# A change to a kernel

A Trainium2 kernel in Tile for eight cores. Each change is traced through the code before it is run; then its result is given, and at the end why.

## The inputs

From the reference program:

~~~python
kernel_name = 'mk_seq_preln_d1_jaxref_r8_8492e7'
~~~

The reference program's inputs, by name, type and shape, before any split over the cores:

~~~text
L0_attn_x: bfloat16 [2, 1024, 128]
L0_attn_h_filter: bfloat16 [4, 128]
L0_attn_g_filter: bfloat16 [4, 128]
L0_attn_h_synth: bfloat16 [4, 128]
L0_attn_g_synth: bfloat16 [4, 128]
L0_attn_norm_gamma: bfloat16 [128]
L0_attn_norm_beta: bfloat16 [128]
L0_ffn_gate_w: bfloat16 [16, 128]
L0_ffn_up_w: bfloat16 [16, 512, 128]
L0_ffn_up_b: bfloat16 [16, 512]
L0_ffn_gw: bfloat16 [16, 512, 128]
L0_ffn_gb: bfloat16 [16, 512]
L0_ffn_down_w: bfloat16 [16, 128, 512]
L0_ffn_down_b: bfloat16 [16, 128]
L0_ffn_sh_gate_w: bfloat16 [256, 128]
L0_ffn_sh_up_w: bfloat16 [256, 128]
L0_ffn_sh_down_w: bfloat16 [128, 256]
~~~

## The kernel

This version passes the check below. Parts that the changes do not touch are left out, as marked.

~~~python
import concourse.bass as bass
from concourse import mybir
F32 = mybir.dt.float32
F16 = mybir.dt.float16
BF16 = mybir.dt.bfloat16
I32 = mybir.dt.int32
ALU = mybir.AluOpType
ACT = mybir.ActivationFunctionType
G8 = [list(range(8))]
LN_EPS = 1e-5
ATT_EPS = 1e-6
CAP = 256
WARM = dict(wa=8, wb=0, wd=0, we=1, wf=2, wg=2, wi=6, wk=5, wl=1, ws0=1, ws1=5, ws2=4, wq=0, wp=1)
NPASS = 3
BIG = 4096
def input_shard_spec():
    e8 = ("core_a", "core_b", "hbm")
    return {
        "L0_attn_x": ("core_a", None, None),
        "L0_ffn_up_w": (e8, None, None),
        "L0_ffn_up_b": (e8, None),
        "L0_ffn_gw": (e8, None, None),
        "L0_ffn_gb": (e8, None),
        "L0_ffn_down_w": (e8, None, None),
        "L0_ffn_down_b": (e8, None),
    }
def kernel(tc, ins, outs):
    nc = tc.nc
    with tc.manual_schedule():
        _body(tc, nc, ins, outs[0])
def _body(tc, nc, ins, out):
    V, S, P, T = nc.vector, nc.scalar, nc.gpsimd, nc.tensor
    x = ins["L0_attn_x"]
    ds = bass.ds
# ... lines 35 to 37 left out
        tc.psum_pool(name="ps", bufs=1) as pp,
    ):
        def ct(shape, dt, name):
            return cp.tile(shape, dt, name=name)
        def wt(shape, dt, name):
            return wp.tile(shape, dt, name=name)
        def ps1(shape, name, dt=F32):
            return pp.tile(shape, dt, name=name, tag="one", bufs=4)
# ... lines 46 to 48 left out
        V.memset(xh[:], 0.0)
        dz = ct([128, 512], BF16, "dz")
        V.memset(dz[:], 0.0)
        lgr = ct([128, 8, 256], F16, "lgr")
        V.memset(lgr[:], 0.0)
        def warm(key, full):
            n = full.shape[-1]
            for i in range(WARM.get(key, 0)):
                T.matmul(full, lhsT=dz[:, 0:128], rhs=dz[:, 0:n], start=True, stop=True)
        wat = ps1([128, 512], "wat")
        warm("wa", wat[:])
        nc.sync.dma_start(out=xt[:], in_=x2.rearrange("(q p j) c -> p q j c", q=4, j=2))
        nc.sync.dma_start(out=xh[0:8, 1:4, :], in_=x2[0:768, :].rearrange("(q r) c -> r q c", r=256)[248:256])
# ... lines 62 to 90 left out
        nc.sync.dma_start(out=shd[:], in_=ins["L0_ffn_sh_down_w"][:, :])
        def iota(shape, pattern, name, dt=F32, base=0, cm=0):
            t_ = ct(shape, dt, name)
            P.iota(t_[:], pattern=pattern, base=base, channel_multiplier=cm, allow_small_or_imprecise_dtypes=True)
            return t_
        irow = iota([128, 128], [[1, 128]], "irow")
        pcol = iota([128, 1], [[0, 1]], "pcol", cm=1)
        pi = iota([128, 2], [[0, 2]], "pi", dt=I32, cm=1)
# ... lines 99 to 103 left out
        pid = nc.partition_id()
        q = pid % 4
        b4 = pid // 4
        idh = ct([128, 128], F16, "idh")
        idb = ct([128, 128], BF16, "idb")
        V.tensor_scalar(out=idb[:], in0=irow[:], scalar1=pcol[:], scalar2=None, op0=ALU.is_equal)
        V.tensor_scalar(out=idh[:], in0=irow[:], scalar1=pcol[:], scalar2=None, op0=ALU.is_equal)
        pi8 = ct([128, 2], I32, "pi8")
        V.tensor_scalar(out=pi8[:, 0:1], in0=pi[:, 0:1], scalar1=3, scalar2=None, op0=ALU.logical_shift_right)
        V.tensor_scalar(out=pi8[:, 1:2], in0=pi[:, 0:1], scalar1=63, scalar2=None, op0=ALU.bitwise_and)
        pf8 = ct([128, 2], F32, "pf8")
        V.tensor_copy(pf8[:], pi8[:])
        onesh = ct([128, 512], F16, "onesh")
        P.memset(onesh[:], 1.0)
        msk1 = ct([128, 520], F32, "msk1")
        P.memset(msk1[:], 1.0)
# ... lines 120 to 134 left out
        V.memset(kvc[:, 9:10], 0.0)
        P.memset(db[:], 0.0)
        nc.sync.dma_start(out=db[0:1, :], in_=ins["L0_ffn_down_b"][:, :].rearrange("e d -> (e d)").unsqueeze(0))
        wall = ct([128, 48], F16, "wall")
        V.memset(wall[:], 0.0)
        hNa = ct([128, 8, 256], F16, "hNa")
        eoa = [ct([128, 8, 128], F16, "eoa%d" % i) for i in range(4)]
        posd = nc.dram_tensor("posd", [8, 4, 128], F16, kind="Internal")
        posd = posd[:, :, :]
        fall = ct([128, 8, 2, 128], BF16, "fall")
        kva = ct([128, 8, 10], F32, "kva")
        xo = xt[:, ds(q, 1), :, :].rearrange("p a j c -> p (a j) c")
        xhq = xh[:, ds(q, 1), :].rearrange("p a c -> p (a c)")
        mkw = ct([128, 136], F32, "mkw")
        P.tensor_copy(mkw[:], msk1[:, ds(q * 128, 136)])
        mk2 = ct([128, 67], F32, "mk2")
        P.tensor_copy(mk2[:], msk3[:, ds(q * 64, 67)])
        st1 = wt([128, 3, 6], F32, "st1")
        for j in range(2):
# ... lines 154 to 158 left out
        V.bn_stats(out=st1[0:64, 2, :], in_=xhq)
        V.bn_aggr(out=mv1[0:64, 2, :], in_=st1[0:64, 2, :])
# ... lines 161 to 165 left out
        D = ct([128, 18, 128], F16, "D")
# ... lines 167 to 177 left out
        P.tensor_scalar(out=D[:, 3, :], in0=idh[:], scalar1=fT[:, 3:4], scalar2=None, op0=ALU.mult)
        V.tensor_scalar(out=xnh[:], in0=xhq, scalar1=mv1[0:64, 2, 0:1], scalar2=rs1[0:64, 2:3], op0=ALU.subtract, op1=ALU.mult)
# ... lines 180 to 188 left out
        DH = [D[:, k, :] for k in range(4)]
        DG = [D[:, 4 + k, :] for k in range(4)]
        DHS = [D[:, 8 + k, :] for k in range(5)]
        DGS = [D[:, 13 + k, :] for k in range(5)]
# ... lines 193 to 199 left out
        V.tensor_tensor(out=fS[:, :, 3:5], in0=f2[:, :, 0:3:2], in1=f2[:, :, 1:4:2], op=ALU.add)
        V.tensor_tensor(out=fS[:, :, 1:2], in0=f2[:, :, 1:2], in1=f2[:, :, 2:3], op=ALU.add)
        V.tensor_copy(fS[:, :, 0:3:2], f2[:, :, 0:4:3])
        l1s = wt([128, 136], F16, "l1s")
        V.tensor_tensor(out=l1s[:], in0=l1p, in1=mkw[:], op=ALU.mult)
# ... lines 205 to 217 left out
        warm("wf", kvf[:])
        def mkD(i, eng):
            if eng is S:
                S.mul(D[:, 8 + i, :], idh[:], fS[:, i // 5, i % 5:i % 5 + 1])
            else:
                V.tensor_scalar(out=D[:, 8 + i, :], in0=idh[:], scalar1=fS[:, i // 5, i % 5:i % 5 + 1], scalar2=None, op0=ALU.mult)
# ... lines 224 to 229 left out
        qN = wt([64, 128], F16, "qN")
        V.scalar_tensor_tensor(out=qN[:], in0=exN[:], scalar=1.0, in1=reN[:], op0=ALU.min, op1=ALU.add)
        bmask = ct([128, 128], F32, "bmask")
        V.tensor_scalar(out=bmask[:], in0=i8[:].rearrange("p a b -> p (a b)"), scalar1=pf8[:, 0:1],
                        scalar2=1.0 / 256, op0=ALU.is_equal, op1=ALU.mult)
        T.matmul(kvp, lhsT=qN[:], rhs=vN[:, 0:129], start=True, stop=True)
        kvb = wt([128, 128], F32, "kvb")
        V.tensor_tensor(out=kvb[:], in0=kvp[:, 0:128], in1=bmask[:], op=ALU.mult)
        S.copy(kvc[:, 8:9], kvp[:, 128:129])
        V.tensor_reduce(out=kvc[:, 0:8], in_=kvb[:].rearrange("p (a b) -> p b a", b=8), axis=mybir.AxisListType.X, op=ALU.add)
        with (
            tc.collective(replica_groups=G8, shared_outs=[kva[:], lgr[0:2], lgr[2:4], hNa[:], eoa[0][:], eoa[1][:], eoa[2][:], eoa[3][:], posd, fall[:]], sems=12) as cc,
        ):
            s_kv, s_lh, s_ll, s_hN, s_pos, s_e0, s_e1, s_e2, s_e3, s_f0, s_f1, s_f2 = cc.sems
            s_eo = (s_e0, s_e1, s_e2, s_e3)
            cc.remote_dma_broadcast_einops(kva[:], kvc[:], remote_sem=s_kv, repeat="R p f -> S p R f")
            xob = wt([128, 2, 128], F32, "xob")
            P.tensor_tensor(out=xob[:], in0=xo, in1=bet[:].unsqueeze(1).broadcast_to([128, 2, 128]), op=ALU.add)
            zx = ct([128, 4, 9], F16, "zx")
            P.memset(zx[:], 0.0)
            rmask = ct([128, 4, 9], F16, "rmask")
            P.memset(rmask[:], 1.0)
            P.memset(rmask[:, :, 0:1], 0.0)
            hm = ct([128, 2, 128], F16, "hm")
            P.memset(hm[:], 0.0)
            P.memset(hm[0:64, 0, :], 1.0)
            P.memset(hm[64:128, 1, :], 1.0)
# ... lines 257 to 262 left out
            with tc.psum_pool(name="pw", bufs=1) as pw:
                gps = pw.tile([128, 32], BF16, name="gps", tag="w", bufs=2)
# ... lines 265 to 268 left out
                for k in range(4):
                    T.matmul(h2p[:], lhsT=DG[k], rhs=l1s[:, ds(k, 67, 2)], start=(k == 0), stop=(k == 3))
                T.transpose(gps[:, 0:16], gwr[:], idb[0:16, 0:16])
                T.transpose(gps[:, 16:32], brow[:], idb[0:16, 0:16])
                lwf = [ps1([128, 512], "lw%d" % i) for i in range(2)]
                lw = [f_[:, 0:65] for f_ in lwf]
                reT = wt([128, 67], F32, "reT")
                V.tensor_scalar(out=reT[:], in0=ltT[:], scalar1=0.0, scalar2=None, op0=ALU.max)
                exT = wt([128, 67], F32, "exT")
                S.activation(exT[:], ltT[:], ACT.Exp)
                wN = ct([128, 2], F16, "wN")
                V.tensor_copy(wN[:], gps[:, ds(pid * 2, 2)])
                V.tensor_copy(wall[:].rearrange("p (a b) -> p a b", b=16)[:, 0:3:2, :], gps[:, 0:16].unsqueeze(1).broadcast_to([128, 2, 16]))
                wsq = wt([128, 2], F16, "wsq")
                V.tensor_tensor(out=wsq[:], in0=wN[:], in1=wN[:], op=ALU.mult)
                nps = ps1([128, 1], "nps")
                for e in range(2):
                    T.matmul(nps[:], lhsT=wsq[:, e:e + 1].broadcast_to([128, 128]), rhs=onesh[:, 0:1], start=(e == 0), stop=(e == 1))
                bnd = wt([128, 1], F32, "bnd")
                warm("wg", lwf[0][:])
                qT = wt([128, 67], F16, "qT")
                V.scalar_tensor_tensor(out=qT[:], in0=exT[:], scalar=1.0, in1=reT[:], op0=ALU.min, op1=ALU.add)
                for i in (8, 9, 5, 6):
                    mkD(i, S)
# ... lines 293 to 301 left out
                def wtrans(dst, srcs, name):
                    pt_ = pw.tile([128, 512], BF16, name=name, tag="w", bufs=2)
                    for i, s_ in enumerate(srcs):
                        T.transpose(pt_[:, 128 * i:128 * i + 128], s_, idb[:])
                    S.copy(dst, pt_[:, 0:128 * len(srcs)])
                S.activation(bnd[:], nps[:], ACT.Ln, scale=128 * 1.05, bias=epst[:, 1:2])
                S.activation(bnd[:], bnd[:], ACT.Exp, scale=0.5)
                gsb = ct([128, 18], F32, "gsb")
                V.tensor_copy(gsb[:, 2:18], gps[:, 16:32])
                cc.wait_inc(s_kv, 16, acquire=[kva[:]])
                kvs = wt([128, 9], F32, "kvs")
                V.tensor_reduce(out=kvs[:], in_=kva[:, ds(b4 * 4, 4), 0:9].rearrange("p r f -> p f r"), axis=mybir.AxisListType.X, op=ALU.add)
                zm = wt([128, 128], F16, "zm")
                V.tensor_scalar(out=zm[:], in0=bmask[:], scalar1=kvs[:, 8:9], scalar2=None, op0=ALU.mult)
                kvm = wt([128, 128], F16, "kvm")
                V.scalar_tensor_tensor(out=kvm[:].rearrange("p (a b) -> p a b", b=8), in0=bmask[:].rearrange("p (a b) -> p a b", b=8), scalar=256.0,
                                       in1=kvs[:, 0:8].unsqueeze(1).broadcast_to([128, 16, 8]), op0=ALU.mult, op1=ALU.mult)
                lo = [pw.tile([128, 128], F32, name="lo%d" % i, tag="lo%d" % i, bufs=1) for i in range(2)]
                taps1 = (((3, 0), (4, 1)), ((0, 0), (1, 1), (2, 2)))
                for par in range(2):
                    for i, (c, o) in enumerate(taps1[par]):
                        T.matmul(lw[par], lhsT=DGS[c], rhs=h2s[:, o:o + 65], start=(i == 0), stop=False)
                den = ps1([128, 67], "den")
# ... lines 325 to 330 left out
                for par in range(2):
                    T.matmul(lo[par][:], lhsT=xnT[:, ds(8 + par, 128, 2)], rhs=idh[:], start=True, stop=False)
                    for c, o in taps0[par]:
                        T.matmul(lo[par][:], lhsT=h1s[:, o:o + 128], rhs=DGS[c], start=False, stop=False)
                rd = wt([128, 67], F32, "rd")
                S.activation(rd[:], den[:], ACT.Ln, bias=epst[:, 2:3])
                S.activation(rd[:], rd[:], ACT.Exp, scale=-1.0)
                at = wt([128, 67], F16, "at")
                S.preload_act_table_set("abs_reciprocal_sqrt_and_small")
                wtrans(shT[:], [shg[:, 0, :], shg[:, 1, :], shu[:, 0, :], shu[:, 1, :]], "shp")
                V.tensor_tensor(out=at[:], in0=num[:], in1=rd[:], op=ALU.mult)
                wtrans(shdT[:], [shd[:, 0:128], shd[:, 128:256]], "shdp")
                W0 = lambda: wtrans(gwT[:, 0, :], [gw[:, 0, t, :] for t in range(4)], "gwp0")
                W1 = lambda: wtrans(uwT[:, 0, :], [uw[:, 0, t, :] for t in range(4)], "uwp0")
                l1w = wt([128, 130], F16, "l1w")
                for par in range(2):
                    n_ = len(taps1[par])
                    for i, (c, o) in enumerate(taps1[par]):
                        T.matmul(lw[par], lhsT=DHS[c], rhs=at[:, o:o + 65], start=False, stop=(i == n_ - 1))
                    V.tensor_tensor(out=l1w[:].rearrange("c (i s) -> c s i", s=2)[:, par, :], in0=lw[par],
# ... lines 351 to 367 left out
                for j in range(2):
                    V.bn_aggr(out=mv2[:, j, :], in_=st2[:, j, :])
                    S.activation(rs2[:, j:j + 1], mv2[:, j, 1:2], ACT.Abs_reciprocal_sqrt, bias=epst[:, 0:1])
                for j in range(2):
                    V.scalar_tensor_tensor(out=ya[:, j, :], in0=lo[j][:], scalar=mv2[:, j, 0:1], in1=gam[:], op0=ALU.subtract, op1=ALU.mult)
                for j in range(2):
                    V.scalar_tensor_tensor(out=x1[:, j, :], in0=ya[:, j, :], scalar=rs2[:, j:j + 1], in1=xob[:, j, :], op0=ALU.mult, op1=ALU.add)
                W0()
                W1()
                lgf0 = ps1([128, 512], "lgown")
                warm("wi", lgf0[:])
                for j in range(2):
                    V.bn_stats(out=st3[:, j, :], in_=x1[:, j, :])
                for j in range(2):
                    V.bn_aggr(out=mv3[:, j, :], in_=st3[:, j, :])
                    S.activation(rs3[:, j:j + 1], mv3[:, j, 1:2], ACT.Abs_reciprocal_sqrt, bias=epst[:, 0:1])
                hps = [ps1([128, 128], "hps%d" % j, F16) for j in range(2)]
                for j in range(2):
                    V.tensor_scalar(out=h16[:, 128 * j:128 * j + 128], in0=x1[:, j, :], scalar1=mv3[:, j, 0:1], scalar2=rs3[:, j:j + 1],
                                    op0=ALU.subtract, op1=ALU.mult)
                    T.transpose(hps[j][:], h16[:, 128 * j:128 * j + 128], idh[:])
                S.copy(hT[:, 0:128], hps[0][:])
                V.tensor_copy(hT[:, 128:256], hps[1][:])
                lgo = lgf0[0:48, 0:256]
                T.matmul(lgo, lhsT=wall[:], rhs=hT[:], start=True, stop=True)
                lhi = wt([48, 256], F16, "lhi")
                llo = wt([48, 256], F16, "llo")
                S.copy(lhi[:], lgo)
                cc.remote_dma_broadcast_einops(lgr[0:2], lhi[0:16], remote_sem=s_lh, rearrange="R (S e) f -> S e R f")
                V.tensor_tensor(out=llo[32:48], in0=lgo[32:48], in1=lhi[32:48], op=ALU.subtract)
                cc.remote_dma_broadcast_einops(lgr[2:4], llo[32:48], remote_sem=s_ll, rearrange="R (S e) f -> S e R f")
                S.preload_act_table_set("silu_and_others")
                cc.remote_dma_broadcast_einops(hNa[:], h16[:], remote_sem=s_hN, repeat="R p f -> S p R f")
                lgf = ps1([128, 512], "lgn")
                warm("wk", lgf[:])
                sel = ct([128, 128], F16, "sel")
                V.tensor_scalar(out=pi8[:, 0:1], in0=pi[:, 0:1], scalar1=1, scalar2=None, op0=ALU.bitwise_and)
                podd = wt([128, 2], F32, "podd")
                V.tensor_scalar(out=sel[:], in0=irow[:], scalar1=64.0, scalar2=None, op0=ALU.is_ge)
                V.tensor_copy(podd[:, 0:1], pi8[:, 0:1])
                V.tensor_scalar(out=podd[:, 1:2], in0=pcol[:], scalar1=4.0, scalar2=None, op0=ALU.is_lt)
                V.tensor_scalar(out=sel[:], in0=sel[:], scalar1=podd[:, 0:1], scalar2=podd[:, 1:2], op0=ALU.is_equal, op1=ALU.mult)
                step = wt([128, NPASS], F32, "step")
                for i in range(NPASS):
                    V.tensor_scalar(out=step[:, i:i + 1], in0=bnd[:], scalar1=2.0 / 64 ** (i + 1), scalar2=None, op0=ALU.mult)
                kst = wt([128, NPASS], F32, "kst")
                V.tensor_scalar(out=kst[:], in0=step[:], scalar1=pf8[:, 1:2], scalar2=None, op0=ALU.mult)
                thr = wt([128, NPASS], F32, "thr")
                V.tensor_tensor(out=thr[:, 0:1], in0=kst[:, 0:1], in1=bnd[:], op=ALU.subtract)
                qn = wt([128, 3], F32, "qn")
                cfin = wt([128, 2], F32, "cfin")
                V.scalar_tensor_tensor(out=cfin[:, 0:1], in0=bnd[:], scalar=-1.0, in1=step[:, 0:1], op0=ALU.mult, op1=ALU.subtract)
                V.tensor_tensor(out=qn[:, 0:1], in0=cfin[:, 0:1], in1=kst[:, 1:2], op=ALU.add)
                V.tensor_tensor(out=cfin[:, 0:1], in0=cfin[:, 0:1], in1=step[:, 1:2], op=ALU.subtract)
                V.tensor_tensor(out=qn[:, 2:3], in0=cfin[:, 0:1], in1=kst[:, 2:3], op=ALU.add)
                V.tensor_tensor(out=cfin[:, 1:2], in0=cfin[:, 0:1], in1=step[:, 2:3], op=ALU.subtract)
                bhalf = ct([128, 128], F16, "bhalf")
                V.tensor_copy(bhalf[:].rearrange("p (e k) -> p e k", e=2), hm[:, :, 0:64])
                umat = ct([128, 128], F16, "umat")
                uimat = ct([128, 128], F16, "uimat")
                V.tensor_scalar(out=umat[:], in0=irow[:], scalar1=pcol[:], scalar2=None, op0=ALU.is_gt)
                V.tensor_scalar(out=uimat[:], in0=irow[:], scalar1=pcol[:], scalar2=None, op0=ALU.is_ge)
                ones_n = ct([128, 128], F16, "ones_n")
                P.memset(ones_n[:], -1.0)
                cbig = ct([128, 64], F16, "cbig")
# ... lines 433 to 435 left out
                ubig = ct([128, 128], F16, "ubig")
                P.tensor_tensor(out=ubig[:], in0=umat[:], in1=ibig[:], op=ALU.add)
                umat_n = ct([128, 128], F16, "umat_n")
                uimat_n = ct([128, 128], F16, "uimat_n")
                ubig_n = ct([128, 128], F16, "ubig_n")
                for dst_, src_ in ((umat_n, umat), (uimat_n, uimat), (ubig_n, ubig)):
                    P.tensor_scalar(out=dst_[:], in0=src_[:], scalar1=-1.0, scalar2=None, op0=ALU.mult)
                slot = ct([128, 2], F32, "slot")
                V.tensor_scalar(out=slot[:, 0:1], in0=pcol[:], scalar1=0.0, scalar2=None, op0=ALU.add)
                V.tensor_scalar(out=slot[:, 1:2], in0=pcol[:], scalar1=128.0, scalar2=None, op0=ALU.add)
            with tc.psum_pool(name="pl", bufs=1, reuse_waits="tile") as pl:
                def ps2(shape, name, dt=F32):
                    return pl.tile(shape, dt, name=name, tag="two", bufs=2)
                cc.wait_inc(s_lh, 16, acquire=[lgr[0:2]])
                cc.wait_inc(s_ll, 16, acquire=[lgr[2:4]])
                lgB = [ps2([128, 1024], "lgB%d" % i) for i in range(2)]
                for c in range(4):
                    T.matmul(lgB[c // 2][:, 512 * (c % 2):512 * (c % 2) + 512], lhsT=sel[:],
                             rhs=lgr[:, 2 * c:2 * c + 2, :].rearrange("p a b -> p (a b)"), start=True, stop=True)
                lgn = lgf[:, 0:32].rearrange("p (a b) -> p a b", b=2)
                warm("wl", lgf[:])
                for r in range(8):
                    for par in range(2):
                        T.matmul(lgn[:, 2 * r + par, :], lhsT=lgr[:, r, 128 * par:128 * par + 128], rhs=sel[:, 0:128:64], start=True, stop=True)
                lgs = wt([128, 2, 2, 8], F32, "lgs")
                jkD = wt([128, 1024], F16, "jkD")
                jkA = wt([128, 1024], F16, "jkA")
                cnt = wt([128, 2, NPASS], F32, "cnt")
                flg = wt([128, NPASS], F16, "flg")
                acc = wt([128, 2, 2, 2], F32, "acc")
                lohi = wt([128, 2, 2], F32, "lohi")
                nns, nnes = [], []
                for i in range(NPASS):
                    V.tensor_scalar(out=jkD[:], in0=lgB[0][:], scalar1=thr[:, i:i + 1], scalar2=CAP - 512.0 - 1024.0, op0=ALU.is_lt, op1=ALU.add,
                                    accum_out=cnt[:, 0, i:i + 1])
                    S.activation(jkA[:], lgB[1][:], ACT.Sign, scale=-1.0, bias=thr[:, i:i + 1], accum_out=cnt[:, 1, i:i + 1])
                    pt_ = ps1([128, 512], "wsp%d" % i, BF16)
                    for t in range(4):
                        T.transpose(pt_[:, 128 * t:128 * t + 128], uw[:, 1, t, :] if i == 0 else dw[:, i - 1, 128 * t:128 * t + 128], idb[:])
                    S.copy((uwT[:, 1, :], dwT[:, 0, :], dwT[:, 1, :])[i], pt_[:])
                    V.scalar_tensor_tensor(out=flg[:, i:i + 1], in0=cnt[:, 1, i:i + 1], scalar=-0.5, in1=cnt[:, 0, i:i + 1],
                                           op0=ALU.mult, op1=ALU.is_ge)
                    if i == 0:
                        V.tensor_copy(lgs[:].rearrange("p a e r -> p r a e"), lgn.rearrange("p (r a) e -> p r a e", a=2))
                    else:
                        if i == 1:
                            V.scalar_tensor_tensor(out=qn[:, 1:2], in0=nns[-1], scalar=step[:, 0:1], in1=qn[:, 2:3], op0=ALU.mult, op1=ALU.add)
                        prev = cfin[:].unsqueeze(2).broadcast_to([128, 2, 2]) if i == 1 else acc[:, 0]
                        V.scalar_tensor_tensor(out=acc[:, i - 1], in0=nnes[-1].unsqueeze(1).broadcast_to([128, 2, 2]), scalar=step[:, i - 1:i], in1=prev, op0=ALU.mult, op1=ALU.add)
                    if i + 1 < NPASS:
                        nnf = ps1([128, 512], "nn%d" % i)
                        nn = nnf[:, 0:1]
                        nns.append(nn)
                        warm("ws%d" % i, nnf[:])
                        T.matmul(nn, lhsT=bhalf[:], rhs=flg[:, i:i + 1], start=True, stop=True)
                    nnef = ps1([128, 512], "nne%d" % i)
                    nne = nnef[:, 0:2]
                    nnes.append(nne)
                    if i + 1 == NPASS:
                        warm("ws2", nnef[:])
                    for e in range(2):
                        T.matmul(nne[:, e:e + 1], lhsT=hm[:, e, :], rhs=flg[:, i:i + 1], start=True, stop=True)
                    if i + 1 < NPASS:
                        V.scalar_tensor_tensor(out=thr[:, i + 1:i + 2], in0=nn, scalar=step[:, i:i + 1], in1=qn[:, i:i + 1], op0=ALU.mult, op1=ALU.add)
                    else:
                        V.scalar_tensor_tensor(out=lohi[:], in0=nne.unsqueeze(1).broadcast_to([128, 2, 2]), scalar=step[:, i:i + 1], in1=acc[:, 1],
                                               op0=ALU.mult, op1=ALU.add)
                mk = wt([128, 2, 2, 2, 8], F16, "mk")
                for i in range(2):
                    V.tensor_tensor(out=mk[:, :, i], in0=lgs[:], in1=lohi[:, i, :].unsqueeze(1).unsqueeze(3).broadcast_to([128, 2, 2, 8]), op=ALU.is_ge)
                mkf = mk[:].rearrange("p a h e r -> p a (h e) r")
                V.tensor_tensor(out=zx[:, :, 1:9], in0=mk[:, 0].rearrange("p h e r -> p (h e) r"), in1=mk[:, 1].rearrange("p h e r -> p (h e) r"), op=ALU.add)
                xs = wt([128, 4, 9], F16, "xs")
                V.tensor_tensor_scan(out=xs[:].rearrange("p e k -> p (e k)"), data0=rmask[:].rearrange("p e k -> p (e k)"),
# ... lines 510 to 544 left out
                cols = [[None] * 16, [None] * 16]
                def pool_cols(e, j0, n):
                    for j in range(j0, j0 + n):
                        pm1 = ct([128, 256], F16, "pm%d_%d" % (e, j))
                        P.tensor_scalar(out=pm1[:], in0=itab[:], scalar1=posf[:, e, j - 14:j - 13], scalar2=None, op0=ALU.is_equal)
                        cols[e][j] = pm1[:]
# ... lines 551 to 558 left out
                cc.remote_dma_broadcast_einops(posd, posT[:], remote_sem=s_pos, rearrange="R (S g) p -> S R g p")
                cc.wait_inc(s_pos, 16, acquire=[posd])
                posB = ct([128, 2, 8, 2, 128], F16, "posB")
                for e in range(2):
                    nc.sync.dma_start(out=posB[:, e].rearrange("k r a p -> k r (a p)"),
                                      in_=posd[:, 2 * e:2 * e + 2, :].rearrange("r a p -> r (a p)").unsqueeze(0).broadcast_to([128, 8, 256]))
            with tc.psum_pool(name="pg", bufs=1, reuse_waits="tile") as pg:
                cc.wait_inc(s_hN, 16, acquire=[hNa[:]])
                def onehots(e, j0, n):
                    pm = ct([128, 256, n], F16, "pm%d_%d" % (e, j0))
                    V.tensor_tensor(out=pm[:], in0=(itab2 if n == 2 else itab4)[:], in1=pose[:, e, j0:j0 + n].unsqueeze(1).broadcast_to([128, 256, n]), op=ALU.is_equal)
                    for j in range(n):
                        cols[e][j0 + j] = pm[:, :, j]
# ... lines 572 to 578 left out
                P.tensor_tensor(out=sac[:], in0=ssu[:], in1=ssl[:], op=ALU.mult)
                def gather(e, xg, js, last=15):
                    for j in js:
                        par, r = j // 8, j % 8
                        T.matmul(xg, lhsT=hNa[:, r, 128 * par:128 * par + 128], rhs=cols[e][j], start=(j == 0), stop=(j == last))
# ... lines 584 to 587 left out
                gu = [[], []]
                def score(e):
                    lsp = ps1([128, 2], "lsp%d" % e)
                    for h in range(2):
                        T.matmul(lsp[:, h:h + 1], lhsT=xin[e][:, 128 * h:128 * h + 128], rhs=wN[:, e:e + 1], start=True, stop=True)
                    S.activation(sc[e][:], lsp[:], ACT.Tanh, scale=0.5)
                    V.tensor_scalar(out=sc[e][:], in0=sc[e][:], scalar1=0.5, scalar2=0.5, op0=ALU.mult, op1=ALU.add)
                def gate_up(e):
                    for t2 in range(2):
                        for wT in (gwT, uwT):
                            g_ = pg.tile([128, 512], F32, name="gu%d%d" % (e, len(gu[e])), tag="g", bufs=4)
                            for i in range(2):
                                t = 2 * t2 + i
                                T.matmul(g_[:, 256 * i:256 * i + 256], lhsT=wT[:, e, 128 * t:128 * t + 128], rhs=xin[e][:], start=True, stop=True)
                            gu[e].append(g_)
                def act(e):
                    for t in range(4):
                        sl = wt([128, 256], F16, "sl%d%d" % (e, t))
                        c = slice(256 * (t % 2), 256 * (t % 2) + 256)
                        S.activation(sl[:], gu[e][2 * (t // 2)][:, c], ACT.Silu, bias=gsb[:, 2 + 4 * e + t:3 + 4 * e + t])
                        ac = wt([128, 256], F16, "ac%d%d" % (e, t))
                        V.scalar_tensor_tensor(out=ac[:], in0=gu[e][2 * (t // 2) + 1][:, c], scalar=gsb[:, 10 + 4 * e + t:11 + 4 * e + t],
                                               in1=sl[:], op0=ALU.add, op1=ALU.mult)
                        acts[e].append(ac)
                def down(e, mid=None):
                    ep = [ps1([128, 128], "ep%d%d" % (e, h)) for h in range(2)]
                    for h in range(2):
# ... lines 615 to 624 left out
                pt = ct([128, 2, 2, 8, 2, 128], F16, "pt")
                def tokrows(e, h):
                    V.tensor_scalar(out=pt[:, h, e].rearrange("p a b c -> p (a b c)"), in0=posB[:, e].rearrange("p a b c -> p (a b c)"),
                                    scalar1=slot[:, h:h + 1], scalar2=None, op0=ALU.is_equal)
# ... lines 629 to 644 left out
                fo = [wt([128, 128], BF16, "fo%d" % i) for i in range(2)]
                def combine(i, par, rs=range(8)):
                    e, h = i // 2, i % 2
                    for R in rs:
                        T.matmul(fin[par][:], lhsT=pt[:, h, e, R, par, :], rhs=eoa[i][:, R, :], start=False, stop=(i == 3 and R == 7))
                def arrived(i):
                    cc.wait_inc(s_eo[i], 16, acquire=[eoa[i][:]])
                for par in range(2):
                    for t in range(2):
# ... lines 654 to 675 left out
                for h in range(2):
                    cc.remote_dma_broadcast_einops(fall[halves[h], :, 1, :], fo[1][halves[h], :], remote_sem=(s_f1, s_f2)[h], repeat="R p f -> S p R f")
                cc.wait_inc(s_f0, 16, acquire=[fall[:, :, 0, :]])
                for h in range(2):
                    cc.wait_inc((s_f1, s_f2)[h], 16, acquire=[fall[halves[h], :, 1, :]])
                    nc.sync.dma_start(out=outp[halves[h]], in_=fall[halves[h]].rearrange("p r a f -> p r (a f)"))
~~~

## The check

Each version is built for the chip and then run in the instruction-level simulator with its race detector on. The run must end, and the outputs must be finite and agree with the reference within bounds. A version can fail by a data race, a semaphore race, a deadlock, NaN or inf, wrong values, a read of memory that it has not written, or a refusal by the build. The simulator fills memory that was never written with NaN and refuses most reads of bytes that still belong to an earlier tile. Tile gives a tile its slot at its first write; tiles of one tag take their slots in the order in which the code first writes them, while other ready work may be reordered; a deadlock over slots is found when the kernel is built. The race detector takes semaphore waits and drains, with what follows from them, as order. Queue order serves between TensorE's matmuls and transposes, except in the row-tile case below; on another engine it does not order a compute instruction's write after an earlier compute instruction's read, whatever the distance. It also counts as data races, when nothing orders them, two engines on one PSUM bank and 32-partition quadrant, reads included; two matmuls from different row tiles of one tiling mode into one bank and quadrant; and two Pool instructions in which different Q7 cores both read or both write the same 16 partitions, the cores being counted from each operand's start partition. A wait on an engine's compute instruction covers its earlier compute instructions. Most reads of SBUF or PSUM bytes last written under another tensor's name are refused, padding included.

## Change 1, to the kernel above

~~~diff
--- before.py
+++ after.py
@@ -10,7 +10,7 @@
 LN_EPS = 1e-5
 ATT_EPS = 1e-6
 CAP = 256
-WARM = dict(wa=8, wb=0, wd=0, we=1, wf=2, wg=2, wi=6, wk=5, wl=1, ws0=1, ws1=5, ws2=4, wq=0, wp=1)
+WARM = dict(wa=8, wb=0, wd=0, we=1, wf=2, wg=2, wi=6, wk=4, wl=1, ws0=1, ws1=5, ws2=4, wq=0, wp=1)
 NPASS = 3
 BIG = 4096
 def input_shard_spec():
@@ -49,8 +49,6 @@
         V.memset(xh[:], 0.0)
         dz = ct([128, 512], BF16, "dz")
         V.memset(dz[:], 0.0)
-        lgr = ct([128, 8, 256], F16, "lgr")
-        V.memset(lgr[:], 0.0)
         def warm(key, full):
             n = full.shape[-1]
             for i in range(WARM.get(key, 0)):
@@ -113,6 +111,11 @@
         V.tensor_scalar(out=pi8[:, 1:2], in0=pi[:, 0:1], scalar1=63, scalar2=None, op0=ALU.bitwise_and)
         pf8 = ct([128, 2], F32, "pf8")
         V.tensor_copy(pf8[:], pi8[:])
+        cst = [2.0 / 64 ** (i + 1) for i in range(NPASS)]
+        base = [-1.0, -1.0 - cst[0], -1.0 - cst[0] - cst[1], -1.0 - cst[0] - cst[1] - cst[2]]
+        ctab = ct([128, 8], F32, "ctab")
+        for i, (a_, b_) in enumerate([(0.0, c_) for c_ in cst] + [(cst[1], base[1]), (cst[2], base[2]), (0.0, base[2]), (0.0, base[3]), (cst[0], base[0])]):
+            P.tensor_scalar(out=ctab[:, i:i + 1], in0=pf8[:, 1:2], scalar1=a_, scalar2=b_, op0=ALU.mult, op1=ALU.add)
         onesh = ct([128, 512], F16, "onesh")
         P.memset(onesh[:], 1.0)
         msk1 = ct([128, 520], F32, "msk1")
@@ -135,14 +138,14 @@
         V.memset(kvc[:, 9:10], 0.0)
         P.memset(db[:], 0.0)
         nc.sync.dma_start(out=db[0:1, :], in_=ins["L0_ffn_down_b"][:, :].rearrange("e d -> (e d)").unsqueeze(0))
-        wall = ct([128, 48], F16, "wall")
-        V.memset(wall[:], 0.0)
+        hTa = ct([128, 8, 256], F16, "hTa")
         hNa = ct([128, 8, 256], F16, "hNa")
         eoa = [ct([128, 8, 128], F16, "eoa%d" % i) for i in range(4)]
         posd = nc.dram_tensor("posd", [8, 4, 128], F16, kind="Internal")
         posd = posd[:, :, :]
         fall = ct([128, 8, 2, 128], BF16, "fall")
         kva = ct([128, 8, 10], F32, "kva")
+        cntr = ct([128, 8, 1], F32, "cntr")
         xo = xt[:, ds(q, 1), :, :].rearrange("p a j c -> p (a j) c")
         xhq = xh[:, ds(q, 1), :].rearrange("p a c -> p (a c)")
         mkw = ct([128, 136], F32, "mkw")
@@ -238,9 +241,9 @@
         S.copy(kvc[:, 8:9], kvp[:, 128:129])
         V.tensor_reduce(out=kvc[:, 0:8], in_=kvb[:].rearrange("p (a b) -> p b a", b=8), axis=mybir.AxisListType.X, op=ALU.add)
         with (
-            tc.collective(replica_groups=G8, shared_outs=[kva[:], lgr[0:2], lgr[2:4], hNa[:], eoa[0][:], eoa[1][:], eoa[2][:], eoa[3][:], posd, fall[:]], sems=12) as cc,
+            tc.collective(replica_groups=G8, shared_outs=[kva[:], cntr[:], hTa[:], hNa[:], eoa[0][:], eoa[1][:], eoa[2][:], eoa[3][:], posd, fall[:]], sems=12) as cc,
         ):
-            s_kv, s_lh, s_ll, s_hN, s_pos, s_e0, s_e1, s_e2, s_e3, s_f0, s_f1, s_f2 = cc.sems
+            s_kv, s_hT, s_ct, s_hN, s_pos, s_e0, s_e1, s_e2, s_e3, s_f0, s_f1, s_f2 = cc.sems
             s_eo = (s_e0, s_e1, s_e2, s_e3)
             cc.remote_dma_broadcast_einops(kva[:], kvc[:], remote_sem=s_kv, repeat="R p f -> S p R f")
             xob = wt([128, 2, 128], F32, "xob")
@@ -276,15 +279,14 @@
                 V.tensor_scalar(out=reT[:], in0=ltT[:], scalar1=0.0, scalar2=None, op0=ALU.max)
                 exT = wt([128, 67], F32, "exT")
                 S.activation(exT[:], ltT[:], ACT.Exp)
-                wN = ct([128, 2], F16, "wN")
-                V.tensor_copy(wN[:], gps[:, ds(pid * 2, 2)])
-                V.tensor_copy(wall[:].rearrange("p (a b) -> p a b", b=16)[:, 0:3:2, :], gps[:, 0:16].unsqueeze(1).broadcast_to([128, 2, 16]))
-                wsq = wt([128, 2], F16, "wsq")
-                V.tensor_tensor(out=wsq[:], in0=wN[:], in1=wN[:], op=ALU.mult)
-                nps = ps1([128, 1], "nps")
+                w16 = ct([128, 16], F16, "w16")
+                V.tensor_copy(w16[:], gps[:, 0:16])
+                wsq = wt([128, 16], F16, "wsq")
+                V.tensor_tensor(out=wsq[:], in0=w16[:], in1=w16[:], op=ALU.mult)
+                nps = ps1([128, 8], "nps")
                 for e in range(2):
-                    T.matmul(nps[:], lhsT=wsq[:, e:e + 1].broadcast_to([128, 128]), rhs=onesh[:, 0:1], start=(e == 0), stop=(e == 1))
-                bnd = wt([128, 1], F32, "bnd")
+                    T.matmul(nps[:], lhsT=onesh[:, 0:128], rhs=wsq[:, e:16:2], start=(e == 0), stop=(e == 1))
+                bnd = wt([128, 8], F32, "bnd")
                 warm("wg", lwf[0][:])
                 qT = wt([128, 67], F16, "qT")
                 V.scalar_tensor_tensor(out=qT[:], in0=exT[:], scalar=1.0, in1=reT[:], op0=ALU.min, op1=ALU.add)
@@ -308,6 +310,8 @@
                 S.activation(bnd[:], bnd[:], ACT.Exp, scale=0.5)
                 gsb = ct([128, 18], F32, "gsb")
                 V.tensor_copy(gsb[:, 2:18], gps[:, 16:32])
+                wN = ct([128, 2], F16, "wN")
+                V.tensor_copy(wN[:], gps[:, ds(pid * 2, 2)])
                 cc.wait_inc(s_kv, 16, acquire=[kva[:]])
                 kvs = wt([128, 9], F32, "kvs")
                 V.tensor_reduce(out=kvs[:], in_=kva[:, ds(b4 * 4, 4), 0:9].rearrange("p r f -> p f r"), axis=mybir.AxisListType.X, op=ALU.add)
@@ -339,6 +343,18 @@
                 S.preload_act_table_set("abs_reciprocal_sqrt_and_small")
                 wtrans(shT[:], [shg[:, 0, :], shg[:, 1, :], shu[:, 0, :], shu[:, 1, :]], "shp")
                 V.tensor_tensor(out=at[:], in0=num[:], in1=rd[:], op=ALU.mult)
+                thr8 = wt([128, 8], F32, "thr8")
+                V.tensor_scalar(out=thr8[:], in0=bnd[:], scalar1=ctab[:, 7:8], scalar2=None, op0=ALU.mult)
+                srch = wt([128, 8], F32, "srch")
+                V.tensor_scalar(out=srch[:], in0=ctab[:], scalar1=bnd[:, ds(pid, 1)], scalar2=None, op0=ALU.mult)
+                step = srch[:, 0:3]
+                q0, q2 = srch[:, 3:4], srch[:, 4:5]
+                cfin = srch[:, 5:7]
+                q1 = wt([128, 1], F32, "q1")
+                thr = wt([128, NPASS], F32, "thr")
+                fac = wt([128, 8], F32, "fac")
+                V.memset(fac[:], 1.0)
+                V.memset(fac[:, 1:8:2], 0.5)
                 wtrans(shdT[:], [shd[:, 0:128], shd[:, 128:256]], "shdp")
                 W0 = lambda: wtrans(gwT[:, 0, :], [gw[:, 0, t, :] for t in range(4)], "gwp0")
                 W1 = lambda: wtrans(uwT[:, 0, :], [uw[:, 0, t, :] for t in range(4)], "uwp0")
@@ -374,8 +390,8 @@
                     V.scalar_tensor_tensor(out=x1[:, j, :], in0=ya[:, j, :], scalar=rs2[:, j:j + 1], in1=xob[:, j, :], op0=ALU.mult, op1=ALU.add)
                 W0()
                 W1()
-                lgf0 = ps1([128, 512], "lgown")
-                warm("wi", lgf0[:])
+                lgf = ps1([128, 512], "lgn")
+                warm("wi", lgf[:])
                 for j in range(2):
                     V.bn_stats(out=st3[:, j, :], in_=x1[:, j, :])
                 for j in range(2):
@@ -388,45 +404,32 @@
                     T.transpose(hps[j][:], h16[:, 128 * j:128 * j + 128], idh[:])
                 S.copy(hT[:, 0:128], hps[0][:])
                 V.tensor_copy(hT[:, 128:256], hps[1][:])
-                lgo = lgf0[0:48, 0:256]
-                T.matmul(lgo, lhsT=wall[:], rhs=hT[:], start=True, stop=True)
-                lhi = wt([48, 256], F16, "lhi")
-                llo = wt([48, 256], F16, "llo")
-                S.copy(lhi[:], lgo)
-                cc.remote_dma_broadcast_einops(lgr[0:2], lhi[0:16], remote_sem=s_lh, rearrange="R (S e) f -> S e R f")
-                V.tensor_tensor(out=llo[32:48], in0=lgo[32:48], in1=lhi[32:48], op=ALU.subtract)
-                cc.remote_dma_broadcast_einops(lgr[2:4], llo[32:48], remote_sem=s_ll, rearrange="R (S e) f -> S e R f")
+                cc.remote_dma_broadcast_einops(hTa[:], hT[:], remote_sem=s_hT, repeat="R p f -> S p R f")
+            with tc.psum_pool(name="pl", bufs=1, reuse_waits="tile") as pl:
+                def ps2(shape, name, dt=F32):
+                    return pl.tile(shape, dt, name=name, tag="two", bufs=2)
+                lgL = [ps2([128, 1024], "lgL%d" % i) for i in range(2)]
+                jkD = wt([128, 1024], F16, "jkD")
+                jkA = wt([128, 1024], F16, "jkA")
+                cn8 = wt([128, 8, 1], F32, "cn8")
+                for c in range(8):
+                    lg_ = lgL[c % 2][:, 256 * (c // 2):256 * (c // 2) + 256]
+                    T.matmul(lg_, lhsT=w16[:, 2 * c:2 * c + 2].unsqueeze(2).broadcast_to([128, 2, 64]), rhs=hT[:], start=True, stop=True)
+                for c in range(0, 8, 2):
+                    c0 = 256 * (c // 2)
+                    V.tensor_scalar(out=jkD[:, c0:c0 + 256], in0=lgL[0][:, c0:c0 + 256], scalar1=thr8[:, c:c + 1], scalar2=-0.5, op0=ALU.is_lt, op1=ALU.add,
+                                    accum_out=cn8[:, c, :])
+                    S.activation(jkA[:, c0:c0 + 256], lgL[1][:, c0:c0 + 256], ACT.Sign, scale=-1.0, bias=thr8[:, c + 1:c + 2], accum_out=cn8[:, c + 1, :])
+                cc.remote_dma_broadcast_einops(cntr[:], cn8[:], remote_sem=s_ct, rearrange="R p S f -> S p R f")
                 S.preload_act_table_set("silu_and_others")
                 cc.remote_dma_broadcast_einops(hNa[:], h16[:], remote_sem=s_hN, repeat="R p f -> S p R f")
-                lgf = ps1([128, 512], "lgn")
                 warm("wk", lgf[:])
-                sel = ct([128, 128], F16, "sel")
-                V.tensor_scalar(out=pi8[:, 0:1], in0=pi[:, 0:1], scalar1=1, scalar2=None, op0=ALU.bitwise_and)
-                podd = wt([128, 2], F32, "podd")
-                V.tensor_scalar(out=sel[:], in0=irow[:], scalar1=64.0, scalar2=None, op0=ALU.is_ge)
-                V.tensor_copy(podd[:, 0:1], pi8[:, 0:1])
-                V.tensor_scalar(out=podd[:, 1:2], in0=pcol[:], scalar1=4.0, scalar2=None, op0=ALU.is_lt)
-                V.tensor_scalar(out=sel[:], in0=sel[:], scalar1=podd[:, 0:1], scalar2=podd[:, 1:2], op0=ALU.is_equal, op1=ALU.mult)
-                step = wt([128, NPASS], F32, "step")
-                for i in range(NPASS):
-                    V.tensor_scalar(out=step[:, i:i + 1], in0=bnd[:], scalar1=2.0 / 64 ** (i + 1), scalar2=None, op0=ALU.mult)
-                kst = wt([128, NPASS], F32, "kst")
-                V.tensor_scalar(out=kst[:], in0=step[:], scalar1=pf8[:, 1:2], scalar2=None, op0=ALU.mult)
-                thr = wt([128, NPASS], F32, "thr")
-                V.tensor_tensor(out=thr[:, 0:1], in0=kst[:, 0:1], in1=bnd[:], op=ALU.subtract)
-                qn = wt([128, 3], F32, "qn")
-                cfin = wt([128, 2], F32, "cfin")
-                V.scalar_tensor_tensor(out=cfin[:, 0:1], in0=bnd[:], scalar=-1.0, in1=step[:, 0:1], op0=ALU.mult, op1=ALU.subtract)
-                V.tensor_tensor(out=qn[:, 0:1], in0=cfin[:, 0:1], in1=kst[:, 1:2], op=ALU.add)
-                V.tensor_tensor(out=cfin[:, 0:1], in0=cfin[:, 0:1], in1=step[:, 1:2], op=ALU.subtract)
-                V.tensor_tensor(out=qn[:, 2:3], in0=cfin[:, 0:1], in1=kst[:, 2:3], op=ALU.add)
-                V.tensor_tensor(out=cfin[:, 1:2], in0=cfin[:, 0:1], in1=step[:, 2:3], op=ALU.subtract)
                 bhalf = ct([128, 128], F16, "bhalf")
-                V.tensor_copy(bhalf[:].rearrange("p (e k) -> p e k", e=2), hm[:, :, 0:64])
+                P.tensor_copy(bhalf[:].rearrange("p (e k) -> p e k", e=2), hm[:, :, 0:64])
                 umat = ct([128, 128], F16, "umat")
                 uimat = ct([128, 128], F16, "uimat")
-                V.tensor_scalar(out=umat[:], in0=irow[:], scalar1=pcol[:], scalar2=None, op0=ALU.is_gt)
-                V.tensor_scalar(out=uimat[:], in0=irow[:], scalar1=pcol[:], scalar2=None, op0=ALU.is_ge)
+                P.tensor_scalar(out=umat[:], in0=irow[:], scalar1=pcol[:], scalar2=None, op0=ALU.is_gt)
+                P.tensor_scalar(out=uimat[:], in0=irow[:], scalar1=pcol[:], scalar2=None, op0=ALU.is_ge)
                 ones_n = ct([128, 128], F16, "ones_n")
                 P.memset(ones_n[:], -1.0)
                 cbig = ct([128, 64], F16, "cbig")
@@ -441,46 +444,47 @@
                 for dst_, src_ in ((umat_n, umat), (uimat_n, uimat), (ubig_n, ubig)):
                     P.tensor_scalar(out=dst_[:], in0=src_[:], scalar1=-1.0, scalar2=None, op0=ALU.mult)
                 slot = ct([128, 2], F32, "slot")
-                V.tensor_scalar(out=slot[:, 0:1], in0=pcol[:], scalar1=0.0, scalar2=None, op0=ALU.add)
-                V.tensor_scalar(out=slot[:, 1:2], in0=pcol[:], scalar1=128.0, scalar2=None, op0=ALU.add)
-            with tc.psum_pool(name="pl", bufs=1, reuse_waits="tile") as pl:
-                def ps2(shape, name, dt=F32):
-                    return pl.tile(shape, dt, name=name, tag="two", bufs=2)
-                cc.wait_inc(s_lh, 16, acquire=[lgr[0:2]])
-                cc.wait_inc(s_ll, 16, acquire=[lgr[2:4]])
+                P.tensor_scalar(out=slot[:, 0:1], in0=pcol[:], scalar1=0.0, scalar2=None, op0=ALU.add)
+                P.tensor_scalar(out=slot[:, 1:2], in0=pcol[:], scalar1=128.0, scalar2=None, op0=ALU.add)
+                cc.wait_inc(s_hT, 16, acquire=[hTa[:]])
+                wB = wN[:].unsqueeze(2).broadcast_to([128, 2, 64])
                 lgB = [ps2([128, 1024], "lgB%d" % i) for i in range(2)]
                 for c in range(4):
-                    T.matmul(lgB[c // 2][:, 512 * (c % 2):512 * (c % 2) + 512], lhsT=sel[:],
-                             rhs=lgr[:, 2 * c:2 * c + 2, :].rearrange("p a b -> p (a b)"), start=True, stop=True)
+                    T.matmul(lgB[c // 2][:, 512 * (c % 2):512 * (c % 2) + 512], lhsT=wB,
+                             rhs=hTa[:, 2 * c:2 * c + 2, :].rearrange("p a b -> p (a b)"), start=True, stop=True)
                 lgn = lgf[:, 0:32].rearrange("p (a b) -> p a b", b=2)
-                warm("wl", lgf[:])
                 for r in range(8):
                     for par in range(2):
-                        T.matmul(lgn[:, 2 * r + par, :], lhsT=lgr[:, r, 128 * par:128 * par + 128], rhs=sel[:, 0:128:64], start=True, stop=True)
+                        T.matmul(lgn[:, 2 * r + par, :], lhsT=hTa[:, r, 128 * par:128 * par + 128], rhs=wN[:], start=True, stop=True)
                 lgs = wt([128, 2, 2, 8], F32, "lgs")
-                jkD = wt([128, 1024], F16, "jkD")
-                jkA = wt([128, 1024], F16, "jkA")
                 cnt = wt([128, 2, NPASS], F32, "cnt")
                 flg = wt([128, NPASS], F16, "flg")
                 acc = wt([128, 2, 2, 2], F32, "acc")
                 lohi = wt([128, 2, 2], F32, "lohi")
                 nns, nnes = [], []
                 for i in range(NPASS):
-                    V.tensor_scalar(out=jkD[:], in0=lgB[0][:], scalar1=thr[:, i:i + 1], scalar2=CAP - 512.0 - 1024.0, op0=ALU.is_lt, op1=ALU.add,
-                                    accum_out=cnt[:, 0, i:i + 1])
-                    S.activation(jkA[:], lgB[1][:], ACT.Sign, scale=-1.0, bias=thr[:, i:i + 1], accum_out=cnt[:, 1, i:i + 1])
+                    if i > 0:
+                        V.tensor_scalar(out=jkD[:], in0=lgB[0][:], scalar1=thr[:, i:i + 1], scalar2=CAP - 512.0 - 1024.0, op0=ALU.is_lt, op1=ALU.add,
+                                        accum_out=cnt[:, 0, i:i + 1])
+                        S.activation(jkA[:], lgB[1][:], ACT.Sign, scale=-1.0, bias=thr[:, i:i + 1], accum_out=cnt[:, 1, i:i + 1])
                     pt_ = ps1([128, 512], "wsp%d" % i, BF16)
                     for t in range(4):
                         T.transpose(pt_[:, 128 * t:128 * t + 128], uw[:, 1, t, :] if i == 0 else dw[:, i - 1, 128 * t:128 * t + 128], idb[:])
                     S.copy((uwT[:, 1, :], dwT[:, 0, :], dwT[:, 1, :])[i], pt_[:])
-                    V.scalar_tensor_tensor(out=flg[:, i:i + 1], in0=cnt[:, 1, i:i + 1], scalar=-0.5, in1=cnt[:, 0, i:i + 1],
-                                           op0=ALU.mult, op1=ALU.is_ge)
+                    if i == 0:
+                        cc.wait_inc(s_ct, 16, acquire=[cntr[:]])
+                        csum = wt([128, 1], F32, "csum")
+                        V.tensor_reduce(out=csum[:], in_=cntr[:].rearrange("p r f -> p f r"), axis=mybir.AxisListType.X, op=ALU.add)
+                        V.tensor_scalar(out=flg[:, 0:1], in0=csum[:], scalar1=fac[:, ds(pid, 1)], scalar2=1024.0 - CAP, op0=ALU.mult, op1=ALU.is_le)
+                    else:
+                        V.scalar_tensor_tensor(out=flg[:, i:i + 1], in0=cnt[:, 1, i:i + 1], scalar=-0.5, in1=cnt[:, 0, i:i + 1],
+                                               op0=ALU.mult, op1=ALU.is_ge)
                     if i == 0:
                         V.tensor_copy(lgs[:].rearrange("p a e r -> p r a e"), lgn.rearrange("p (r a) e -> p r a e", a=2))
                     else:
                         if i == 1:
-                            V.scalar_tensor_tensor(out=qn[:, 1:2], in0=nns[-1], scalar=step[:, 0:1], in1=qn[:, 2:3], op0=ALU.mult, op1=ALU.add)
-                        prev = cfin[:].unsqueeze(2).broadcast_to([128, 2, 2]) if i == 1 else acc[:, 0]
+                            V.scalar_tensor_tensor(out=q1[:], in0=nns[-1], scalar=step[:, 0:1], in1=q2, op0=ALU.mult, op1=ALU.add)
+                        prev = cfin.unsqueeze(2).broadcast_to([128, 2, 2]) if i == 1 else acc[:, 0]
                         V.scalar_tensor_tensor(out=acc[:, i - 1], in0=nnes[-1].unsqueeze(1).broadcast_to([128, 2, 2]), scalar=step[:, i - 1:i], in1=prev, op0=ALU.mult, op1=ALU.add)
                     if i + 1 < NPASS:
                         nnf = ps1([128, 512], "nn%d" % i)
@@ -496,7 +500,7 @@
                     for e in range(2):
                         T.matmul(nne[:, e:e + 1], lhsT=hm[:, e, :], rhs=flg[:, i:i + 1], start=True, stop=True)
                     if i + 1 < NPASS:
-                        V.scalar_tensor_tensor(out=thr[:, i + 1:i + 2], in0=nn, scalar=step[:, i:i + 1], in1=qn[:, i:i + 1], op0=ALU.mult, op1=ALU.add)
+                        V.scalar_tensor_tensor(out=thr[:, i + 1:i + 2], in0=nn, scalar=step[:, i:i + 1], in1=(q0, q1[:])[i], op0=ALU.mult, op1=ALU.add)
                     else:
                         V.scalar_tensor_tensor(out=lohi[:], in0=nne.unsqueeze(1).broadcast_to([128, 2, 2]), scalar=step[:, i:i + 1], in1=acc[:, 1],
                                                op0=ALU.mult, op1=ALU.add)
~~~

### Trace

1. Hunks in order.
 - `WARM`: `wk` 5→4.
 - `lgr` and its memset go.
 - New `cst`, `base`, `ctab` [128,8] F32, eight columns written by Pool.
 - `wall` goes; `hTa` [128,8,256] F16 and `cntr` [128,8,1] F32 arrive.
 - `shared_outs` and the names of 12 semaphores change: `s_hT`, `s_ct` replace `s_lh`, `s_ll`.
 - `w16`, `wsq` [128,16], `nps` and `bnd` [128,8] replace the two-column forms.
 - The `wN` copy moves after the `gsb` copy.
 - New `thr8`, `srch`, `q1`, `fac`; `thr` moves up.
 - `lgf` ("lgn", tag "one") takes the place of `lgown`.
 - The `lgo`/`lhi`/`llo` block and its two broadcasts go; `hT` is broadcast, and `pl` opens earlier.
 - `lgL` (tag "two"), `cn8` and the `cntr` broadcast are added.
 - `sel`, `podd`, `kst`, `qn` go; some constants move from Vector to Pool.
 - `lgB`/`lgn` matmuls read `hTa`.
 - Pass 0 takes its flag from `csum`; the two next-threshold forms are renamed.

2. `ctab`: columns are a·k + b with k = `pf8[:,1]` = p & 63. cst = 1/32, 1/2048, 1/131072. Columns 0–2 are the steps. Column 3 is k·cst1 − 1 − cst0, which equals the old `qn[:,0]` divided by bnd. Column 4 matches the old `qn[:,2]`, 5 and 6 the old `cfin`, and 7 is k·cst0 − 1, the old first `thr`. All eight columns are written before `thr8` and `srch` read them. The coefficients agree.

3. `nps`: are eight columns right? For e = 0, `wsq[:, 0:16:2]` gives 8 columns, and e = 1 gives the other 8, accumulated into the same 8. Column r is the squared norm of rank r's two experts, summed over partitions by `onesh[:, 0:128]`. `bnd[:, ds(pid,1)]` is then the old bnd. Both operands are written before use, and `onesh` is filled near the top.

4. `wN` moved: `gps` is a tag "w" tile with bufs=2 in `pw`. The `wtrans` calls that follow at "shp" and "shdp" come after the moved copy, and the neighbouring `gsb` copy already reads `gps` at that point. The slot is therefore still held. `wN` is first read by the `lgn` and `lgB` matmuls, later.

5. Tag "one", four slots: is there a cycle through `lgf`, which now lives longer? Its first write is `warm("wi", lgf[:])`. Then come hps0, hps1, wsp0, which fill four slots at most with it, and nn0 is the next. nn0 needs one released slot. hps0 and hps1 are read by `S.copy` and `V.tensor_copy` into `hT`, long before, and the `lgs` copy out of `lgn` also precedes the nn0 warm. No cycle is visible.

6. Tag "two", two slots of 4 KiB, two banks each. `lgL0`, `lgL1` take them; `lgB0`, `lgB1` reuse them after the `cn8` reads. Those reads wait for the `lgL` matmuls, which wait for `hT`, `w16` and the closed `pw` tiles. `ps` takes four banks and `pl` four, a total of eight. Vector reads only `lgL[0]`, Scalar only `lgL[1]`, in separate banks. All eight matmuls precede the reads in the text, so Tile orders same-bank pairs. In the matmuls, c = 0 goes to `lgL0` columns 0–255, c = 3 to `lgL1` 256–511, c = 7 to `lgL1` 768–1023; none crosses a 512-column bank, the limit that the Trainium skill's PSUM page sets for one matmul.

7. Weights: `w16[:, 2c:2c+2]` broadcast [128,2,64] gives M = 128 with row e·64 + k. That matches `hm` halves and k = p & 63. Stride-0 stationary operands were already in use in `wsq`'s old form, with one free dim; two free dims are element steps along the partition, which the ISA operand form holds.

8. Collectives: `hTa` is written by the broadcast and read after `cc.wait_inc(s_hT, 16, acquire=[hTa[:]])`. `cn8` is sent as "R p S f -> S p R f", so core S gets `cntr[:, R]` = rank R's count for S's experts. `cn8` columns 0–7 are all written (even by Vector, odd by Scalar). The wait on `s_ct` precedes the reduce. Twelve names match sems=12.

9. What does the Vector accumulator hold? The kept line for passes 1 and 2 has `scalar2=CAP - 512.0 - 1024.0` = −1280 over 1024 elements. Let L0 and L1 count the elements below thr in the two halves. The Scalar sum is 2·L1 − 1024, and −0.5 times it is 512 − L1. The flag asks 512 − L1 ≥ cnt0. For 2048 tokens and CAP = 256 the right test is L0 + L1 ≤ 1792, so cnt0 must be L0 − 1280. That holds only if scalar2 enters once, as the seed of the add reduction. If it entered per element, cnt0 would be L0 − 1310720, every flag would be 1, and the search in the passing code would always run to the top.

10. Pass 0 now: `scalar2=-0.5, op0=ALU.is_lt, op1=ALU.add` over 256 elements. With step 9's meaning an even column is L − 0.5. An odd column is the Sign sum 2L − 256. `fac` is 1 for even pid and 0.5 for odd, and the test is `csum*fac <= 1024.0 - CAP` = 768.

11. Odd core: the sum is 2·Ltot − 2048, halved Ltot − 1024, so the test is Ltot ≤ 1792, correct. Even core: the sum over 8 ranks is Ltot − 4, so the test is Ltot ≤ 772. The constants fit only a per-element −0.5, which would give Ltot − 1024; step 9's line rules that out.

12. Effect on an even core: pass 0 counts thresholds with Ltot ≤ 772 instead of 1792. bnd is about 11.6 norms of the weight vectors, one coarse step about 0.36. The 772/2048 quantile sits near −0.3 norms, the 1792/2048 one near +1.15, if logits are roughly normal. The coarse bin is about four steps low. Passes 1 and 2 refine only inside that bin, using the right test, so they run to its upper end and cannot recover. Well over 256 tokens then pass `is_ge`, and the 256 slots take different tokens from the reference's top 256. Values stay finite.

13. Remaining: constants moved to Pool (`umat`, `uimat`, `slot`, `bhalf`) read SBUF only. `q1` is written at i = 1 before `(q0, q1[:])[1]` reads it; the tuple at i = 0 uses `q0`. `thr` column 0 is no longer written, and no printed line reads it. `fac` is written whole, then odd columns are rewritten on the same engine, with Tile's dependency between.

14. Forecast: no printed line shows a race, a slot cycle or an unwritten read. The seed of −0.5 is deterministic and upsets expert selection on the four even cores on every schedule. Wrong values are expected at the comparison; the remaining doubt is the accumulator's meaning, which rests on the arithmetic of the kept line.

Verdict before the run: it gives wrong values (chance of passing: 10 in 100).

### Result

The version was refused by the build.

~~~text
AssertionError: matmul: the stationary operand (lhsT) lowers to [[16, 128], [1, 2], [0, 64]], which must be a [K, M] pattern with exactly one free dimension (got 3 dims including the partition dim); slice or rearrange lhsT so its free dims merge (the compiler back end: "RHS AP can only have one free dimension")
~~~

## Trying a fix

The build wants a stationary operand with one free dimension. The refused pattern [[16, 128], [1, 2], [0, 64]] is `w16[:, 2 * c:2 * c + 2].unsqueeze(2).broadcast_to([128, 2, 64])`: 16 is the row of `w16`, 128 its partitions, then two experts at step 1 and 64 repeats at step 0, which cannot merge. `wB` has the same form from `wN`. A contiguous copy of each, laid out by expert and then threshold, gives one free dimension and keeps one matmul per chunk. The refusal hides the count fault: by the kept line with CAP - 512.0 - 1024.0, `scalar2` enters once per accumulation. Eight even-column counts therefore sum to the total minus 4, while the limit 1024.0 - CAP needs the total minus 1024, so the seed must be -128.0.

~~~diff
--- before.py
+++ after.py
@@ -282,4 +282,6 @@
                 w16 = ct([128, 16], F16, "w16")
                 V.tensor_copy(w16[:], gps[:, 0:16])
+                w16b = ct([128, 1024], F16, "w16b")
+                P.tensor_copy(w16b[:].rearrange("p (a b) -> p a b", b=64), w16[:].unsqueeze(2).broadcast_to([128, 16, 64]))
                 wsq = wt([128, 16], F16, "wsq")
                 V.tensor_tensor(out=wsq[:], in0=w16[:], in1=w16[:], op=ALU.mult)
@@ -313,4 +315,6 @@
                 wN = ct([128, 2], F16, "wN")
                 V.tensor_copy(wN[:], gps[:, ds(pid * 2, 2)])
+                wBt = ct([128, 128], F16, "wBt")
+                P.tensor_copy(wBt[:].rearrange("p (a b) -> p a b", b=64), wN[:].unsqueeze(2).broadcast_to([128, 2, 64]))
                 cc.wait_inc(s_kv, 16, acquire=[kva[:]])
                 kvs = wt([128, 9], F32, "kvs")
@@ -415,8 +419,8 @@
                 for c in range(8):
                     lg_ = lgL[c % 2][:, 256 * (c // 2):256 * (c // 2) + 256]
-                    T.matmul(lg_, lhsT=w16[:, 2 * c:2 * c + 2].unsqueeze(2).broadcast_to([128, 2, 64]), rhs=hT[:], start=True, stop=True)
+                    T.matmul(lg_, lhsT=w16b[:, 128 * c:128 * c + 128], rhs=hT[:], start=True, stop=True)
                 for c in range(0, 8, 2):
                     c0 = 256 * (c // 2)
-                    V.tensor_scalar(out=jkD[:, c0:c0 + 256], in0=lgL[0][:, c0:c0 + 256], scalar1=thr8[:, c:c + 1], scalar2=-0.5, op0=ALU.is_lt, op1=ALU.add,
+                    V.tensor_scalar(out=jkD[:, c0:c0 + 256], in0=lgL[0][:, c0:c0 + 256], scalar1=thr8[:, c:c + 1], scalar2=-128.0, op0=ALU.is_lt, op1=ALU.add,
                                     accum_out=cn8[:, c, :])
                     S.activation(jkA[:, c0:c0 + 256], lgL[1][:, c0:c0 + 256], ACT.Sign, scale=-1.0, bias=thr8[:, c + 1:c + 2], accum_out=cn8[:, c + 1, :])
@@ -448,5 +452,5 @@
                 P.tensor_scalar(out=slot[:, 1:2], in0=pcol[:], scalar1=128.0, scalar2=None, op0=ALU.add)
                 cc.wait_inc(s_hT, 16, acquire=[hTa[:]])
-                wB = wN[:].unsqueeze(2).broadcast_to([128, 2, 64])
+                wB = wBt[:]
                 lgB = [ps2([128, 1024], "lgB%d" % i) for i in range(2)]
                 for c in range(4):
~~~

Both stationary operands become 128 contiguous F16 columns, so the refusal should end. With the seed of -128.0, even cores test total - 1024 <= 768, as odd cores already do. The copies cost 2048 + 256 bytes per partition and touch SBUF only, all 128 partitions from partition 0. The remaining risk is a later build refusal, such as the `ds(pid, 1)` scalar operands or the `cntr` broadcast, or a slot order among left-out lines. Chance of passing: 73 in 100.

The patched version passed the check.

The run confirms that the contiguous copies end the refusal and that outputs agree with seed -128.0; the patched version was not run on a chip. It tested both edits together, so wrong values from -0.5 remain an argument from the kept line. The patch cures the fault for the check, `wB` included. It gives up the copy-free broadcast views: two Pool copies and 2304 bytes per partition are added.

## Why change 1 failed

The deciding rule is the build's: a stationary operand must be a [K, M] pattern whose free dimensions merge into one. It comes from the message, not from the operand encoding in general, which has room for more dimensions. Before the change, the `lgB` matmuls took `lhsT=sel[:]`, a tile already written out over 128 adjacent columns, which needed no repeat in the operand.

The second rule is the kernel's own, from the passing line with `CAP - 512.0 - 1024.0`: with `op1=ALU.add` and `accum_out`, `scalar2` counts once per accumulation.

On a chip. The build refuses this version, so no program exists and nothing reaches a chip.

The trace in hindsight. Step 7 went wrong: "two free dims are element steps along the partition, which the ISA operand form holds". It carried the general operand encoding over to the stationary operand unchecked. It had itself noted that `wsq`'s old form has "one free dim": `wsq[:, e:e + 1].broadcast_to([128, 128])` is a single [0, 128]. Every `lhsT` printed before the change likewise reduces to one free step, while the new one mixes steps 1 and 0. That difference was the thing to test.

Step 14 and the verdict therefore named the wrong failure: the build refused the version before any value was compared, and the accumulator's meaning was not the only doubt left. Step 1 has a slip without effect: the old `nps` and `bnd` had one column each, not two.

Steps 9 to 11 hold as arithmetic. The patched version, with the seed that they call for, passed; the seed of -0.5 was never run past the build, so the wrong values that step 14 expects were not observed.

Step 12 mixed units: bnd is about 11.6 times the two experts' combined norm, while the quantiles are in one expert's norm. With equal norms the gap is about three coarse steps, not four.

To carry over. When a change gives a matmul a new view as `lhsT`, by a broadcast or otherwise, write out its step and count pairs and check that its free dimensions merge into one; `[1, 2], [0, 64]` do not.
